# A change to a kernel

A Trainium2 kernel in raw Bass. Each change is traced through the code before it is run; then its result is given, and at the end why.

## The inputs

From the reference program:

~~~python
kernel_name = 'mk_xattn_ffn_d2_seqx_r8_d050d2'
~~~

The reference program's inputs, by name, type and shape:

~~~text
x: float32 [16, 128, 128]
ctx_1024: float32 [16, 128, 128]
fside_BxSx4_0: float32 [16, 128, 4]
L0_xattn_Wq: float32 [1024, 128]
L0_xattn_bq: float32 [1024]
L0_xattn_Wk: float32 [1024, 128]
L0_xattn_bk: float32 [1024]
L0_xattn_Wv: float32 [1024, 128]
L0_xattn_bv: float32 [1024]
L0_xattn_Wo: float32 [128, 1024]
L0_xattn_bo: float32 [128]
L0_xattn_Wg: float32 [16, 8]
L0_xattn_bg: float32 [16]
L0_ffn_w1: float32 [512, 128]
L0_ffn_b1: float32 [512]
L0_ffn_w2: float32 [128, 512]
L0_ffn_b2: float32 [128]
L1_xattn_igate_kernel: float32 [384, 8]
L1_xattn_igate_bias: float32 [8]
L1_xattn_fgate_kernel: float32 [384, 8]
L1_xattn_fgate_bias: float32 [8]
L1_ffn_router_w: float32 [128, 16]
L1_ffn_gate_w: float32 [16, 128, 64]
L1_ffn_up_w: float32 [16, 128, 64]
L1_ffn_down_w: float32 [16, 64, 128]
L1_ffn_shared_gate_w: float32 [128, 128]
L1_ffn_shared_up_w: float32 [128, 128]
L1_ffn_shared_down_w: float32 [128, 128]
~~~

## The kernel

This version passes the check below. Parts that the changes do not touch are left out, as marked.

~~~python
from contextlib import ExitStack
import math
import concourse.bass as bass
from concourse import mybir
F32 = mybir.dt.float32
BF16 = mybir.dt.bfloat16
F16 = mybir.dt.float16
# ... lines 8 to 14 stand in the diff
DK = 64
HD = H0 * DK
CH = HD // P
# ... lines 18 to 25 left out
H1 = 8
HW1 = P // H1
GH1 = H1 // 2
STACK = 3 * HW1
# ... lines 30 to 35 left out
ROUND = 1.5 * 2.0 ** 23
# ... lines 37 to 40 left out
W_UP = 64.0
# ... lines 42 to 44 left out
def after(eng, sem, value):
    if isinstance(value, int) and value <= 0:
        return
    eng.wait_ge(sem, value)
class Order:
    def __init__(self, sem):
        self.eng, self.sem, self.n = None, sem, 0
    def on(self, eng):
        self.eng = eng
        return self
    def add(self, ins):
        self.n += 1
        ins.then_inc(self.sem, 1)
    def sync(self):
        self.eng.wait_ge(self.sem, self.n)
    def then(self, ins):
        self.add(ins)
        self.sync()
# ... lines 63 to 73 left out
def build(nc, T, out, stage):
    ctx = ExitStack()
    with ctx:
        def sb(name, shape, dt=F32, where=ctx):
            return where.enter_context(nc.sbuf_tensor(name, shape, dt))
        x_sb = sb("x_sb", [P, B, P])
        ctx_sb = sb("ctx_sb", [P, B, P])
        ctxT2 = sb("ctxT2", [P, 2, B, P], F16)
        ident = sb("ident", [P, P])
        identb = sb("identb", [P, P], BF16)
        bnst = sb("bnst", [P, B, 6])
        mv = sb("mv", [P, B, 2])
        rstd = sb("rstd", [P, B])
        steps = dict(dve=Order(ctx.enter_context(nc.semaphore("dve_order"))),
                     pool=Order(ctx.enter_context(nc.semaphore("pool_order"))),
                     asked=ctx.enter_context(nc.semaphore("sqrt_asked")),
                     shift=sb("ln_shift", [P, B]),
                     shift_ready=ctx.enter_context(nc.semaphore("ln_shift_ready")),
                     dve_xn=ctx.enter_context(nc.semaphore("dve_xn")),
                     act_xn=ctx.enter_context(nc.semaphore("act_xn")),
                     given=ctx.enter_context(nc.semaphore("sqrt_given")),
                     spent=[])
        later = dict(
# ... lines 97 to 103 left out
            q2=sb("q2", [P, FC, P], BF16),
            moe_w=sb("moe_w", [P, 3, NC, P]),
            rw=sb("rw", [P, E1]),
# ... lines 107 to 112 stand in the diff
            moe_lo=ctx.enter_context(nc.semaphore("moe_lo")),
            q_ready=ctx.enter_context(nc.semaphore("ffn_q_ready")),
        )
        for_attention = ExitStack()
        with for_attention:
            attention_phases(nc, T, sb, for_attention, x_sb, ctx_sb, ctxT2, ident, identb, bnst, mv, rstd,
                             later, steps)
        with ExitStack() as for_mlstm:
            ahead = dict(
                kS=sb("kS", [P, GH1, B, P], F16, for_mlstm),
                rowW=sb("rowW", [P, B // 4, H1, P], BF16, for_mlstm),
                rowX=sb("rowX", [P, B // 4, H1, P], BF16, for_mlstm),
                kS_in=for_mlstm.enter_context(nc.semaphore("ml_kS_in")),
                rows_set=for_mlstm.enter_context(nc.semaphore("ml_rows_set")),
# ... lines 127 to 133 stand in the diff
                                ahead)
        if stage >= 4:
            with ExitStack() as scope:
                moe_phase(nc, sb, scope, x_sb, ident, identb, bnst, mv, rstd, steps, later, out)
        else:
            s_out = ctx.enter_context(nc.semaphore("s_out"))
            with nc.Block() as block:
                @block.sync
                def _(sp):
                    sp.dma_start(out.rearrange("b s d -> s b d"), x_sb[:]).then_inc(s_out, 16)
                    sp.wait_ge(s_out, 16)
def attention_phases(nc, T, sb, scope, x_sb, ctx_sb, ctxT2, ident, identb, bnst, mv, rstd, later, steps):
# ... lines 146 to 169 left out
def prepare_phase(nc, T, sb, scope, x_sb, ctx_sb, ctxT2, ident, identb, bnst, mv, rstd, steps,
                  xT2, wT2, woT, kron2, spin, spun, biasT, bo_row, beta, alpha, gamma, least2,
                  arg, turns, whole, wave, emb2, vx2):
    def sem(name):
        steps["spent"].append(nc.alloc_semaphore(name=name))
        return steps["spent"][-1]
    raw = sb("raw", [P, 4, CH, P], F32, scope)
    xn = sb("xn", [P, B, P], F32, scope)
    box = sb("box", [P, B, 4], F32, scope)
    place = sb("place", [P, B, 4], F32, scope)
# ... lines 180 to 221 left out
        sem(n) for n in ("x_in", "ctx_in", "wo_in", "box_in", "wgh_in", "bias_in"))
    w_in = [sem(f"w{k}_in") for k in range(3)]
    ident_ready, ones_ready, delta_ready = sem("ident_ready"), sem("ones_ready"), sem("delta_ready")
    lnshift_ready, xn_dve, xn_act, xn_pool = (
        sem(n) for n in ("lnshift_ready", "xn_dve", "xn_act", "xn_pool"))
    boxes_ready, repeat_ready, kinds_ready, beta_psum, beta_ready, picked_psum, picked_read, sizes_ready = (
        sem(n) for n in ("boxes_ready", "repeat_ready", "kinds_ready", "beta_psum", "beta_ready", "picked_psum", "picked_read", "sizes_ready"))
    tr_psum, hi_ready, lo_ready, wo_ready = sem("tr_psum"), sem("hi_ready"), sem("lo_ready"), sem("wo_ready")
    dist_ready, square_ready, clip_ready, log_ready, frac_ready, wave_ready, emb_hi, bias_psum, biasT_ready, bo_psum = (
        sem(n) for n in ("dist_ready", "square_ready", "clip_ready", "log_ready", "frac_ready", "wave_ready",
                         "emb_hi", "bias_psum", "biasT_ready", "bo_psum"))
    phase_ready, sizes_psum, angle_ready, rounds_ready, spin_ready, spin_floor, spin_hi_ready, spin2_ready = (
        sem(n) for n in ("phase_ready", "sizes_psum", "angle_ready", "rounds_ready", "spin_ready", "spin_floor",
                         "spin_hi_ready", "spin2_ready"))
    wider_ready, wider_psum, mix_read, mix2_ready, mixer_ready, spun_psum, spun_hi_ready, spun_ready, wgp_ready = (
        sem(n) for n in ("wider_ready", "wider_psum", "mix_read", "mix2_ready", "mixer_ready", "spun_psum",
                         "spun_hi_ready", "spun_ready", "wgp_ready"))
    XN_ACT, XN_POOL = 1, 1
    XN_DVE = 4 - XN_ACT - XN_POOL
    def halves(n):
# ... lines 242 to 259 left out
    with nc.Block() as block:
        @block.sync
        def _(sp):
            sp.dma_start(box[:], T["fside_BxSx4_0"].rearrange("b s c -> s b c")).then_inc(box_in, 16)
            sp.dma_start(x_sb[:], T["x"].rearrange("b s d -> s b d")).then_inc(x_in, 16)
            sp.dma_start(ctx_sb[:], T["ctx_1024"].rearrange("b s d -> s b d")).then_inc(ctx_in, 16)
            for k, name in enumerate(("L0_xattn_Wq", "L0_xattn_Wk", "L0_xattn_Wv")):
                sp.dma_start(raw[:, k], T[name].rearrange("(c p) d -> p c d", p=P)).then_inc(w_in[k], 16)
            sp.dma_start(raw[:, 3], T["L0_xattn_Wo"].rearrange("p (c d) -> p c d", d=P)).then_inc(wo_in, 16)
        @block.scalar
        def _(act):
            act.dma_start(wgh[:, 0:8], T["L0_xattn_Wg"]).then_inc(wgh_in, 16)
            with nc.allow_non_contiguous_dma(reason="16 words of bg, once"):
                act.dma_start(wgh[:, 8:9], T["L0_xattn_bg"].rearrange("(h o) -> h o", o=1)).then_inc(wgh_in, 16)
# ... lines 274 to 290 left out
            def evacuate(n):
                act.wait_ge(tr_psum, n + 1)
                hi, _, up = halves(n)
                nc.scalar.activation(hi, psT[:, n % 3], ACT.Copy, scale=up).then_inc(hi_ready, 1)
            def evacuate_wo(n):
                act.wait_ge(tr_psum, n + 1)
                nc.scalar.activation(woT[:, 4 * n - 56:4 * n - 52], psT[:, n % 3], ACT.Copy,
                                     scale=1.0 / W_UP).then_inc(wo_ready, 1)
# ... lines 299 to 307 left out
            nc.scalar.activation(rstd[:], rstd[:], ACT.Sqrt).then_inc(steps["given"], 1)
# ... lines 309 to 318 left out
            for t in range(4):
                b = 4 * t + 3
                nc.scalar.activation(xn[:, b], x_sb[:, b], ACT.Identity, bias=lnshift[:, b:b + 1],
                                     scale=rstd[:, b:b + 1]).then_inc(xn_act, 1)
# ... lines 323 to 340 left out
        def _(pool):
# ... lines 342 to 355 left out
            pool.dma_start(bo_in[:], T["L0_xattn_bo"].rearrange("(o n) -> o n", o=1)
                           .to_broadcast([P, P])).then_inc(bias_in, 16)
# ... lines 358 to 382 left out
        def _(dve):
# ... lines 384 to 473 left out
            def low_half(n):
                dve.wait_ge(hi_ready, n + 1)
                hi, lo, up = halves(n)
# ... lines 477 to 616 left out
def attention_loop(nc, T, sb, scope, x_sb, ctxT2, identb, ident, bnst, mv, later, steps,
                   xT2, wT2, woT, kron2, spin, spun, biasT, bo_row, beta, alpha, gamma, least2,
                   arg, turns, whole, wave, emb2, vx2):
    def sem(name):
        return scope.enter_context(nc.semaphore(name))
# ... lines 622 to 630 left out
    def bank(name):
        return scope.enter_context(nc.psum_tensor(name, [P, HG, P], F32))
# ... lines 633 to 638 left out
        sem(n) for n in ("qp_psum", "q_ready", "kp_psum", "k_ready", "vp_psum", "vhi_ready", "v_ready"))
    max_psum, negmax_ready, score_psum, prob_ready, geo_psum, gprob_ready, gphi_ready, gplo_ready = (
        sem(n) for n in ("max_psum", "negmax_ready", "score_psum", "prob_ready", "geo_psum", "gprob_ready",
                         "gphi_ready", "gplo_ready"))
    pv_psum, rsum_ready, att_ready, attT_psum, attT_ready, op_psum, x1_ready, stat_ready = (
        sem(n) for n in ("pv_psum", "rsum_ready", "att_ready", "attT_psum", "attT_ready", "op_psum",
                         "x1_ready", "stat_ready"))
    dist_ready, square_ready, clip_ready, log_ready, turns_ready, whole_ready, frac_ready = (
        sem(n) for n in ("geo_dist_ready", "geo_square_ready", "geo_clip_ready", "geo_log_ready", "geo_turns_ready", "geo_whole_ready",
                         "geo_frac_ready"))
# ... lines 649 to 663 left out
    with nc.Block() as block:
# ... lines 665 to 710 left out
        def _(pe):
            mm_ = nc.tensor.matmul
# ... lines 713 to 857 left out
        def _(act):
# ... lines 859 to 898 left out
            def exponentials(b, u):
                act.wait_ge(score_psum, UN * b + u + 1)
                after(act, gprob_ready, UN * b + u - 1)
                nc.scalar.activation(prob[:, u % 2], psS[u % 2][:], ACT.Exp,
                                     scale=DK ** -0.5 / W_UP ** 2).then_inc(prob_ready, 1)
# ... lines 904 to 945 left out
        def _(dve):
            v = nc.vector
            def neg_max(b, u):
                dve.wait_ge(max_psum, UN * b + u + 1)
                after(dve, score_psum, UN * b + u - 1)
                v.tensor_reduce(negmax[:, u % 2], psM[u % 2][:], AX.X, ALU.max, negate=True).then_inc(negmax_ready, 1)
# ... lines 952 to 971 left out
            def v_lo(b, par, half):
                dve.wait_ge(vhi_ready, 2 * b + half + 1)
                v.tensor_tensor(vx2[:, par, 1, 8 * half:8 * half + 8, 0:DK],
                                aux[half][:].rearrange("p a m -> p (a m)").rearrange("p (h e) -> p h e", e=DK),
                                vx2[:, par, 0, 8 * half:8 * half + 8, 0:DK], ALU.subtract).then_inc(v_ready, 1)
            def residual(b):
                dve.wait_ge(op_psum, b + 1)
                dve.wait_ge(x_biased, 4)
                v.tensor_tensor(x_sb[:, b], x_sb[:, b], aux[0][:, 0], ALU.add).then_inc(x1_ready, 1)
                dve.wait_ge(x1_ready, b + 1)
                v.bn_stats(bnst[:, b], x_sb[:, b]).then_inc(stat_ready, 1)
                v.tensor_reduce(later["rowmax"][:, b], x_sb[:, b], AX.X, ALU.max).then_inc(max_ready, 1)
# ... lines 984 to 999 left out
            def fraction(g, par):
                dve.wait_ge(whole_ready, g - 1)
                dve.wait_ge(turns_ready, g - 1)
                v.scalar_tensor_tensor(out=flat(whole[:, par]), in0=flat(whole[:, par]), scalar=ROUND,
                                       in1=flat(turns[:, par]), op0=ALU.subtract,
                                       op1=ALU.subtract).then_inc(frac_ready, 1)
# ... lines 1006 to 1078 left out
def expert_halves(later):
    found = []
    for k in range(3):
        found.append((later["moe_w"][:, k].rearrange("p c d -> p (c d)"),
                      later["moe_w2"][:, k, 0].rearrange("p c d -> p (c d)"),
                      later["moe_w2"][:, k, 1].rearrange("p c d -> p (c d)")))
    found.append((later["rw"][:], later["rw2"][:, 0], later["rw2"][:, 1]))
    return found
# ... lines 1087 to 1089 left out
def layernorm_all(v, steps, count, order, dve, first, bnst, mv, rstd, eps=LN_EPS):
    aggregate(v, order, mv, bnst, range(first, B))
    order.sync()
    v.tensor_scalar(rstd[:], mv[:, :, 1], eps, None, ALU.add).then_inc(steps["asked"], 1)
    dve.wait_ge(steps["given"], count)
    order.then(v.reciprocal(rstd[:], rstd[:]))
    v.scalar_tensor_tensor(out=steps["shift"][:], in0=mv[:, :, 0], scalar=-1.0, in1=rstd[:], op0=ALU.mult,
                           op1=ALU.mult).then_inc(steps["shift_ready"], 1)
ACT_XN = 1
def dve_normalises(v, steps, t, xn, x_sb, mv, rstd):
    for b in range(4 * t, 4 * t + 4 - ACT_XN):
        v.tensor_scalar(xn[:, b], x_sb[:, b], mv[:, b, 0:1], rstd[:, b:b + 1],
                        ALU.subtract, ALU.mult).then_inc(steps["dve_xn"], 1)
def act_normalises(nc, act, steps, phase, xn, x_sb, rstd):
    act.wait_ge(steps["shift_ready"], phase)
    for b in range(B):
        if b % 4 >= 4 - ACT_XN:
            nc.scalar.activation(xn[:, b], x_sb[:, b], ACT.Identity, bias=steps["shift"][:, b:b + 1],
                                 scale=rstd[:, b:b + 1]).then_inc(steps["act_xn"], 1)
def wait_normalised(pe, steps, phase, t):
# ... lines 1110 to 1123 stand in the diff
    def sem(name):
        return scope.enter_context(nc.semaphore(name))
    q1, q2, b1, b2, ws, q_ready = (later[k] for k in ("q1", "q2", "b1", "b2", "ws", "q_ready"))
# ... lines 1127 to 1131 left out
    xn = sb("xn2", [P, B, P], F32, scope)
# ... lines 1133 to 1137 left out
    top = sb("top", [P, 2], F32, scope)
    topall = sb("topall", [P, 2], F32, scope)
# ... lines 1140 to 1142 left out
    round_ = sb("round_", [P, 1], F32, scope)
    psT = [scope.enter_context(nc.psum_tensor(f"psFT{i}", [P, TG, P], F32)) for i in range(2)]
    psW = scope.enter_context(nc.psum_tensor("psFW", [P, FC, 2 * P], BF16))
    psH = [scope.enter_context(nc.psum_tensor(f"psFH{i}", [P, TG * P], F32)) for i in range(2)]
# ... lines 1147 to 1154 stand in the diff
                         "ffn_sc1_ready"))
    hr_ready, hq_ready, y_psum, sc2_ready, row_psum, row_ready, y_done = (
        sem(n) for n in ("ffn_hr_ready", "ffn_hq_ready", "ffn_y_psum", "ffn_sc2_ready", "ffn_row_psum",
                         "ffn_row_ready", "ffn_y_done"))
# ... lines 1159 to 1186 stand in the diff
            nc.scalar.activation(rstd[:], rstd[:], ACT.Sqrt).then_inc(steps["given"], 1)
            act.wait_ge(qT_psum, 1)
            nc.scalar.copy(q1T[:], psW[:, :, 0:P]).then_inc(qT_ready, 1)
            act_normalises(nc, act, steps, 1, xn, x_sb, rstd)
            act.wait_ge(qT_psum, 2)
            nc.scalar.copy(q2T[:], psW[:, :, 0:P]).then_inc(qT_ready, 1)
            act.wait_ge(inv_ready, 1)
            for t in range(NT):
                act.wait_ge(xT_psum, t + 1)
                if t >= 2:
                    act.wait_ge(xq_ready, t - 1)
# ... lines 1198 to 1206 left out
            act.wait_ge(inv_ready, 2)
            for t in range(NT):
                for c in range(BY_ACT[t]):
                    nc.scalar.activation(hid[:, t, c], hid[:, t, c], ACT.Identity, bias=round_[:, 0:1],
                                         scale=inv[:, 1:2]).then_inc(hr_ready, 1)
            act.wait_ge(later["moe_in"], 16 * 7)
            for raw, hi, _ in expert_halves(later):
                nc.scalar.activation(hi, raw, ACT.Copy, scale=W_UP).then_inc(later["moe_hi"], 1)
        @block.vector
        def _(dve):
# ... lines 1217 to 1227 stand in the diff
            order.then(v.tensor_tensor(rowmax, rowmax, rstd[:], ALU.mult))
            v.tensor_reduce(top[:, 0:1], rowmax, AX.X, ALU.max).then_inc(top_ready, 1)
            for t in range(NT):
                dve_normalises(v, steps, t, xn, x_sb, mv, rstd)
                if t == 0:
                    scales(0)
            def quant_bias(bias, sc, rc):
                order.then(v.reciprocal(rc, sc))
                order.then(v.tensor_tensor(bias, bias, rc, ALU.mult))
                order.then(v.tensor_scalar(bias, bias, ROUND, None, ALU.add))
                order.then(v.tensor_scalar(bias, bias, ROUND, None, ALU.subtract))
                order.then(v.tensor_tensor(bias, bias, sc, ALU.mult))
            for t in range(NT):
                dve.wait_ge(xf_ready, t + 1)
                order.then(v.tensor_scalar(xf[:, t % 2], xf[:, t % 2], 255.0, ROUND, ALU.min, ALU.add))
                v.tensor_scalar(xq[:, TG * t:TG * t + TG].rearrange("p b d -> p (b d)"), xf[:, t % 2], ROUND,
                                None, ALU.subtract).then_inc(xq_ready, 1)
# ... lines 1245 to 1248 left out
            for n in range(NT * FC):
                dve.wait_ge(hid_ready, n + 1)
                order.add(v.tensor_reduce(hmax[:, n:n + 1], hid[:, n // FC, n % FC], AX.X, ALU.max))
            order.sync()
            v.tensor_reduce(top[:, 1:2], hmax[:], AX.X, ALU.max).then_inc(top_ready, 1)
            scales(1)
            def rounded(t):
                for c in range(BY_ACT[t], FC):
                    order.add(v.tensor_scalar(hid[:, t, c], hid[:, t, c], inv[:, 1:2], ROUND, ALU.mult, ALU.add))
            def whole(t):
                order.sync()
                dve.wait_ge(hr_ready, sum(BY_ACT[:t + 1]))
                v.tensor_scalar(hq[:, t], hid[:, t], ROUND, 255.0, ALU.subtract, ALU.min).then_inc(hq_ready, 1)
            def scaled(t):
# ... lines 1263 to 1268 stand in the diff
                    order.add(v.bn_stats(bnst[:, b], x_sb[:, b]))
            rounded(0)
            order.then(v.tensor_scalar(sc2[:, 0:1], ws[:, FC:], step[:, 1:2], None, ALU.mult))
# ... lines 1272 to 1276 left out
            v.tensor_copy(row2[:], psR[:]).then_inc(row_ready, 1)
            rounded(1)
            whole(1)
            rounded(2)
            whole(2)
# ... lines 1282 to 1297 stand in the diff
                    pe.wait_ge(qT_ready, k)
# ... lines 1299 to 1304 stand in the diff
                    pe.wait_ge(xf_ready, t - 1)
                for j in range(TG):
                    mm = nc.tensor.transpose(psT[t % 2][:, j], xn[:, TG * t + j], ident[:])
                mm.then_inc(xT_psum, 1)
            pe.wait_ge(qT_ready, 2)
            for t in range(NT):
                pe.wait_ge(xq_ready, t + 1)
                for c in range(FC):
                    n = FC * t + c
                    if n >= 2:
# ... lines 1315 to 1320 stand in the diff
            mm.then_inc(row_psum, 1)
            for t in range(NT):
                pe.wait_ge(hq_ready, t + 1)
                if t >= 2:
                    pe.wait_ge(y_ready, t - 1)
                for j in range(TG):
                    for c in range(FC):
                        mm = mm_(psY[t % 2][:, j], hq[:, t, c, j * P:(j + 1) * P], q2T[:, c],
                                 start=(c == 0), stop=(c == FC - 1))
                mm.then_inc(y_psum, 1)
def mlstm_phase(nc, T, sb, scope, x_sb, ctx_sb, ctxT2, ident, identb, bnst, mv, rstd, steps, later, ahead):
    G = 2
    GH = H1 // G
    VW = HW1 + 1
    RING = 3
    PARTS = ((0, 0), (0, 1), (1, 0))
    def sem(name):
# ... lines 1338 to 1346 stand in the diff
    zeros = sb("zeros", [P, P], F32, scope)
    ones = sb("ones", [P, P], F32, scope)
    csum = sb("csum", [P, P], F32, scope)
# ... lines 1350 to 1355 left out
    eguard = sb("eguard", [P, B, H1], F32, scope)
    future = sb("future", [P, P], BF16, scope)
    qS = sb("qS", [P, GH, B, P], F16, scope)
    kS, rowW, rowX = ahead["kS"], ahead["rowW"], ahead["rowX"]
    v2 = sb("v2", [P, 2, B, H1, VW], F16, scope)
    decay = sb("decay", [P, G, GH, P], F32, scope)
    cmat = sb("cmat", [P, 2, G, GH, P], F32, scope)
    cmat2 = sb("cmat2", [P, 2, 2, G, GH, P], F16, scope)
    num = sb("num", [P, B, H1, VW], F32, scope)
    square = sb("square", [P, 2, H1, HW1], F32, scope)
# ... lines 1366 to 1372 stand in the diff
        return 4 * (b % 4) + b // 4
    def row_of(a, k, row):
        at = 32 * k + row
        return a[at:at + 1].rearrange("o b h q -> o (b h) q")
    with ExitStack() as prep, nc.Block() as block:
        psT = [prep.enter_context(nc.psum_tensor(f"psMT{i}", [P, 4, P], F32)) for i in range(2)]
# ... lines 1379 to 1385 stand in the diff
        abs_ready, soft_ready, gain_ready, guard_ready, guard_psum, eg_ready, vhi_ready = (
            sem(n) for n in ("ml_abs_ready", "ml_soft_ready", "ml_gain_ready", "ml_guard_ready",
# ... lines 1388 to 1401 stand in the diff
                for part in range(NSPLIT):
                    sp.dma_start(row_of(rowX, k, part), peak3[32 * k:32 * k + 32, part]).then_inc(peak_in[k], 16)
        @block.gpsimd
        def _(pool):
# ... lines 1406 to 1408 left out
            order.add(g.memset(v2[:, 0, :, :, HW1:], 1.0))
            order.add(g.memset(v2[:, 1, :, :, HW1:], 0.0))
            order.sync()
            order.add(g.affine_select(out=future[:], in_=future[:], compare_op=ALU.is_gt, fill=0.0,
                                      base=0, pattern=[[-1, P]], channel_multiplier=1))
# ... lines 1414 to 1419 stand in the diff
            order.then(g.tensor_copy(gain3[:, 1], gain_left[:]))
            order.then(g.tensor_tensor(gain_left[:], gain_left[:], gain3[:, 1], ALU.subtract))
            g.tensor_copy(gain3[:, 2], gain_left[:]).then_inc(gain_parts, 1)
            pool.wait_ge(gain_parts, 1)
            for k in range(4):
                for part in range(NSPLIT):
                    pool.dma_start(row_of(rowW, k, NSPLIT + part),
                                   gain3[32 * k:32 * k + 32, part]).then_inc(gain_in[k], 16)
        @block.scalar
        def _(act):
            act.wait_ge(steps["asked"], 3)
            nc.scalar.activation(rstd[:], rstd[:], ACT.Sqrt).then_inc(steps["given"], 1)
            nc.scalar.preload_act_table(ACT.Exp)
            act_normalises(nc, act, steps, 2, xn, x_sb, rstd)
            for t in range(4):
                act.wait_ge(qT_psum, t + 1)
                nc.scalar.copy(qT2[:, 0, 4 * t:4 * t + 4], psT[t % 2][:]).then_inc(qhi_ready, 1)
            nc.scalar.copy(v2[:, 0, :, :, 0:HW1],
                           ctx_sb[:].rearrange("p b (h e) -> p b h e", h=H1)).then_inc(vhi_ready, 1)
# ... lines 1439 to 1444 left out
            nc.scalar.activation(eguard[:].rearrange("p b h -> p (b h)"), psE[:], ACT.Exp,
                                 scale=-1.0).then_inc(eg_ready, 1)
        @block.vector
# ... lines 1448 to 1471 stand in the diff
                                       in1=gb[:, k].unsqueeze(1).to_broadcast([P, B, H1]), op0=ALU.mult,
                                       op1=ALU.add).then_inc(gates_ready, 1)
            dve.wait_ge(gatesT_psum, 1)
# ... lines 1475 to 1478 left out
            order.then(v.tensor_tensor(low[:], low[:], soft[:], ALU.subtract))
            order.then(v.tensor_tensor_scan(csum[:], ones[:], low[:], 0.0, ALU.mult, ALU.add))
            v.tensor_tensor(gain[:], psF[:, 0], csum[:], ALU.subtract).then_inc(gain_ready, 1)
# ... lines 1482 to 1484 left out
            dve.wait_ge(guard_ready, 1)
            for part in range(NSPLIT):
                v.tensor_copy(peak3[:, part], peak[:]).then_inc(parts_ready, 1)
# ... lines 1488 to 1496 stand in the diff
                    pe.wait_ge(qlo_ready, t - 1)
# ... lines 1498 to 1511 stand in the diff
                mm = nc.tensor.transpose(psF[:, k], gates[:, k].rearrange("p b h -> p (b h)"), ident[:])
            mm.then_inc(gatesT_psum, 1)
            pe.wait_ge(guard_ready, 1)
            nc.tensor.transpose(psE[:], guard[:], ident[:]).then_inc(guard_psum, 1)
    with ExitStack() as loop, nc.Block() as block:
        psA = [loop.enter_context(nc.psum_tensor(f"psMA{i}", [P, GH, P], F32)) for i in range(RING)]
        psS = [loop.enter_context(nc.psum_tensor(f"psMS{i}", [P, GH, P], F32)) for i in range(RING)]
        psN = [loop.enter_context(nc.psum_tensor(f"psMN{i}", [P, H1, VW], F32)) for i in range(2)]
# ... lines 1520 to 1522 left out
        sq_ready, ms_ready, x_ready, y_ready = (sem(n) for n in ("ml_sq_ready", "ml_ms_ready", "ml_x_ready",
# ... lines 1524 to 1527 left out
        def _(pool):
            for b in range(B):
                for g in range(G):
                    pool.wait_ge(chi_ready, G * b + g + 1)
                    nc.gpsimd.tensor_tensor(cmat2[:, b % 2, 1, g], cmat[:, b % 2, g], cmat2[:, b % 2, 0, g],
                                            ALU.subtract).then_inc(clo_ready, 1)
            for t in range(4):
                bs = slice(4 * t, 4 * t + 4)
                pool.wait_ge(y_ready, t + 1)
                nc.gpsimd.tensor_tensor(x_sb[:, bs], x_sb[:, bs], xn[:, bs], ALU.add).then_inc(x_ready, 1)
        @block.tensor
        def _(pe):
            mm_ = nc.tensor.matmul
            def exponents(b):
                at = 32 * (b % 4)
# ... lines 1543 to 1550 left out
                for g in range(G):
                    n = G * b + g
                    for j in range(GH):
                        mm = mm_(psA[n % RING][:, j], rowW[at:at + 2 * NSPLIT, b // 4, 2 * j + g],
                                 rowX[at:at + 2 * NSPLIT, b // 4, 2 * j + g], start=False, stop=(j == GH - 1),
                                 skip_group_check=True)
                    mm.then_inc(a_psum, 1)
            def scores(b):
                after(pe, c_ready, G * b + 1 - RING + 1)
                for j in range(GH):
                    for g in range(G):
                        at = 64 * g
                        mm = mm_(psS[(G * b + g) % RING][:, j], kS[at:at + STACK, j, b], qS[at:at + STACK, j, b],
                                 start=True, stop=True)
                        if j == GH - 1:
                            mm.then_inc(s_psum, 1)
            def values(b):
                pe.wait_ge(clo_ready, G * b + G)
                after(pe, n_ready, b - 1)
                for h in range(H1):
                    for c_part, v_part in PARTS:
                        mm = mm_(psN[b % 2][:, h], cmat2[:, b % 2, c_part, h % 2, h // 2], v2[:, v_part, b, h],
# ... lines 1573 to 1579 stand in the diff
                scores(b)
                if b >= 1:
                    values(b - 1)
# ... lines 1583 to 1608 left out
        def _(dve):
# ... lines 1610 to 1623 left out
            def mean_squares(b):
                dve.wait_ge(sq_ready, b + 1)
                v.tensor_reduce(msq[:, b], square[:, b % 2], AX.X, ALU.add).then_inc(ms_ready, 1)
# ... lines 1627 to 1649 left out
            v.tensor_scalar(tmp[:], tmp[:], 1.0 / HW1, 1e-6, ALU.mult, ALU.add).then_inc(steps["asked"], 1)
# ... lines 1651 to 1653 left out
            def statistics(t):
                dve.wait_ge(x_ready, t + 1)
                for b in range(4 * t, 4 * t + 4):
                    order.add(v.bn_stats(bnst[:, b], x_sb[:, b]))
            for t in range(4):
                bs = slice(4 * t, 4 * t + 4)
                v.tensor_tensor(xn[:, bs].rearrange("p b (h e) -> p b h e", h=H1), num[:, bs, :, 0:HW1],
                                factor[:, bs].unsqueeze(3).to_broadcast([P, 4, H1, HW1]),
                                ALU.mult).then_inc(y_ready, 1)
# ... lines 1663 to 1667 left out
def moe_phase(nc, sb, scope, x_sb, ident, identb, bnst, mv, rstd, steps, later, out):
    TG = 4
    NT = B // TG
# ... lines 1671 to 1674 left out
    PARTS = ((0, 0), (0, 1), (1, 0))
    def sem(name):
        return scope.enter_context(nc.semaphore(name))
    w2 = later["moe_w2"]
    rw2 = later["rw2"]
    xn = sb("xn4", [P, B, P], F32, scope)
# ... lines 1681 to 1697 left out
    psC = [scope.enter_context(nc.psum_tensor(f"psEC{i}", [P, TG * P], F32)) for i in range(BANKS)]
# ... lines 1699 to 1701 left out
    psR = psC[0][:, 0:B * E1].rearrange("p (b e) -> p b e", b=B)
    const_ready, xT_psum, xhi_ready, xlo_ready, r_psum, shifted, exp_ready = (
        sem(n) for n in ("moe_const_ready", "moe_xT_psum", "moe_xhi_ready", "moe_xlo_ready", "moe_r_psum",
                         "moe_shifted", "moe_exp_ready"))
# ... lines 1706 to 1708 left out
    gu_psum, g_ready, prod_ready, c_psum, inter_ready, hi_ready, lo_ready, down_done, y_ready, stored = (
        sem(n) for n in ("moe_gu_psum", "moe_g_ready", "moe_prod_ready", "moe_c_psum", "moe_inter_ready",
                         "moe_hi_ready", "moe_lo_ready", "moe_down_done", "moe_y_ready", "moe_stored"))
# ... lines 1712 to 1726 left out
    with nc.Block() as block:
        @block.sync
        def _(sp):
            for t in range(NT):
                sp.wait_ge(y_ready, NT + t + 1)
                sp.dma_start(out[TG * t:TG * t + TG].rearrange("b s d -> s b d"),
                             x_sb[:, TG * t:TG * t + TG]).then_inc(stored, 16)
            sp.wait_ge(stored, 16 * NT)
        @block.gpsimd
        def _(pool):
# ... lines 1737 to 1750 left out
            def low(t):
                pool.wait_ge(hi_ready, t + 1)
                nc.gpsimd.tensor_tensor(inter2[:, t, 1], inter[:, t], inter2[:, t, 0],
                                        ALU.subtract).then_inc(sh_lo, 1)
            def residual(t, copied):
                pool.wait_ge(y_copied, copied)
                nc.gpsimd.tensor_tensor(rows(x_sb, t), rows(x_sb, t), rows(xn, t), ALU.add).then_inc(y_ready, 1)
# ... lines 1758 to 1764 left out
            for t in range(NT - 1):
                pool.wait_ge(y_ready, NT + t)
                residual(t, NT + t + 1)
        @block.scalar
        def _(act):
            act.wait_ge(steps["asked"], 5)
            nc.scalar.activation(rstd[:], rstd[:], ACT.Sqrt).then_inc(steps["given"], 1)
# ... lines 1772 to 1777 left out
            nc.scalar.activation(prob[:], rest[:], ACT.Exp, scale=1.0 / W_UP).then_inc(exp_ready, 1)
# ... lines 1779 to 1786 left out
            def copy_y(bank, t):
                nc.scalar.activation(rows(xn, t), bank[:], ACT.Copy, scale=W_UP ** -2).then_inc(y_copied, 1)
# ... lines 1789 to 1795 left out
            def gate(n, e):
# ... lines 1797 to 1838 left out
        def _(dve):
# ... lines 1840 to 1904 left out
            xs = flat(rows(x_sb, NT - 1))
# ... lines 1906 to 1908 left out
        def _(pe):
            mm_ = nc.tensor.matmul
# ... lines 1911 to 2018 left out
~~~

## The check

Each version is built for the chip and then run in the instruction-level simulator with its race detector on. The run must end, and the outputs must be finite and agree with the reference within bounds. A version can fail by a data race, a semaphore race, a deadlock, NaN or inf, wrong values, a read of memory that it has not written, or a refusal by the build. The simulator fills memory that was never written with NaN and refuses most reads of bytes that still belong to an earlier tile.

## Change 1, to the kernel above

~~~diff
--- before.py
+++ after.py
@@ -8,7 +8,6 @@
 ALU = mybir.AluOpType
 ACT = mybir.ActivationFunctionType
 AX = mybir.AxisListType
-RMAX = bass.bass_isa.ReduceOp.max
 P = 128
 B = 16
 H0 = 16
@@ -107,6 +106,9 @@
             moe_w2=sb("moe_w2", [P, 3, 2, NC, P], F16),
             rw2=sb("rw2", [P, 2, E1], F16),
             rowmax=sb("rowmax", [P, B, 1]),
+            gk=sb("gk", [P, 3, 2, H1]),
+            gb=sb("gb", [P, 2, H1]),
+            gate_in=ctx.enter_context(nc.semaphore("gate_in")),
             ffn_in=ctx.enter_context(nc.semaphore("ffn_in")),
             moe_in=ctx.enter_context(nc.semaphore("moe_in")),
             moe_hi=ctx.enter_context(nc.semaphore("moe_hi")),
@@ -127,7 +129,7 @@
             )
             if stage >= 2:
                 with ExitStack() as scope:
-                    ffn_phase(nc, sb, scope, x_sb, ctxT2, ident, identb, bnst, mv, rstd, steps, later, ahead)
+                    ffn_phase(nc, T, sb, scope, x_sb, ctxT2, ident, identb, bnst, mv, rstd, steps, later, ahead)
             if stage >= 3:
                 with ExitStack() as scope:
                     mlstm_phase(nc, T, sb, scope, x_sb, ctx_sb, ctxT2, ident, identb, bnst, mv, rstd, steps, later,
@@ -1110,14 +1112,13 @@
     groups = B // 4 * (phase - 1) + t + 1
     pe.wait_ge(steps["dve_xn"], (4 - ACT_XN) * groups)
     pe.wait_ge(steps["act_xn"], ACT_XN * groups)
-def stack_parts(eng, dest, halves, order, sem):
+def stack_part(eng, dest, halves, place, part, sem):
     for c in range(GH1):
         for a in range(2):
             row = HW1 * (2 * c + a)
-            for s, part in enumerate(order):
-                at = 64 * a + HW1 * s
-                eng.dma_start(dest[at:at + HW1, c], halves[row:row + HW1, part]).then_inc(sem, 16)
-def ffn_phase(nc, sb, scope, x_sb, ctxT2, ident, identb, bnst, mv, rstd, steps, later, ahead):
+            at = 64 * a + HW1 * place
+            eng.dma_start(dest[at:at + HW1, c], halves[row:row + HW1, part]).then_inc(sem, 16)
+def ffn_phase(nc, T, sb, scope, x_sb, ctxT2, ident, identb, bnst, mv, rstd, steps, later, ahead):
     TG = 4
     NT = B // TG
     BY_ACT = (2, 2, 2, FC)
@@ -1147,8 +1148,8 @@
     psY = [scope.enter_context(nc.psum_tensor(f"psFY{i}", [P, TG, P], F32)) for i in range(2)]
     psR = scope.enter_context(nc.psum_tensor("psFR", [P, 2, P], F32))
     y_ready = sem("ffn_y_ready")
-    top_ready, topall_ready, inv_ready, qT_psum, qT_ready, b2_added = (
-        sem(n) for n in ("ffn_top_ready", "ffn_topall_ready", "ffn_inv_ready", "ffn_qT_psum", "ffn_qT_ready",
+    top_ready, top_psum, inv_ready, qT_psum, qT_ready, b2_added = (
+        sem(n) for n in ("ffn_top_ready", "ffn_top_psum", "ffn_inv_ready", "ffn_qT_psum", "ffn_qT_ready",
                          "ffn_b2_added"))
     xT_psum, xf_ready, xq_ready, h_psum, hid_ready, sc1_ready = (
         sem(n) for n in ("ffn_xT_psum", "ffn_xf_ready", "ffn_xq_ready", "ffn_h_psum", "ffn_hid_ready",
@@ -1159,28 +1160,25 @@
     with nc.Block() as block:
         @block.sync
         def _(sp):
-            stack_parts(sp, ahead["kS"], ctxT2, (0, 0, 1), ahead["kS_in"])
+            gk, gb, w_in = later["gk"], later["gb"], later["gate_in"]
+            for k, name in enumerate(("L1_xattn_igate", "L1_xattn_fgate")):
+                with nc.allow_non_contiguous_dma(reason="small gate weights, once"):
+                    sp.dma_start(gk[:, :, k], T[name + "_kernel"].rearrange("(s p) h -> p s h", p=P)).then_inc(w_in, 16)
+                sp.dma_start(gb[:, k], T[name + "_bias"].rearrange("(o h) -> o h", o=1)
+                             .to_broadcast([P, H1])).then_inc(w_in, 16)
+            for place, part in enumerate((0, 0, 1)):
+                stack_part(sp, ahead["kS"], ctxT2, place, part, ahead["kS_in"])
         @block.gpsimd
         def _(pool):
             order = steps["pool"].on(pool)
-            order.add(nc.gpsimd.memset(round_[:], ROUND))
-            for k in range(2):
-                pool.wait_ge(top_ready, k + 1)
-                order.sync()
-                nc.gpsimd.partition_all_reduce(topall[:, k:k + 1], top[:, k:k + 1], P, RMAX).then_inc(topall_ready, 1)
-                if k == 0:
-                    nc.gpsimd.memset(ahead["rowW"][:], -1.0).then_inc(ahead["rows_set"], 1)
-                    nc.gpsimd.memset(ahead["rowX"][:], 1.0).then_inc(ahead["rows_set"], 1)
+            pool.wait_ge(xq_ready, NT)
+            nc.gpsimd.memset(ahead["rowW"][:], -1.0).then_inc(ahead["rows_set"], 1)
+            nc.gpsimd.memset(ahead["rowX"][:], 1.0).then_inc(ahead["rows_set"], 1)
             pool.wait_ge(row_ready, 1)
             for t in range(NT):
                 xs = x_sb[:, TG * t:TG * t + TG]
                 nc.gpsimd.tensor_tensor(xs, xs, row2[:, 1].unsqueeze(1).to_broadcast([P, TG, P]),
                                         ALU.add).then_inc(b2_added, 1)
-            for t in range(NT):
-                xs = x_sb[:, TG * t:TG * t + TG]
-                pool.wait_ge(b2_added, t + 1)
-                pool.wait_ge(y_ready, t + 1)
-                nc.gpsimd.tensor_tensor(xs, xs, xn[:, TG * t:TG * t + TG], ALU.add).then_inc(y_done, 1)
         @block.scalar
         def _(act):
             act.wait_ge(steps["asked"], 2)
@@ -1217,11 +1215,13 @@
             v = nc.vector
             order = steps["dve"].on(dve)
             def scales(k):
-                dve.wait_ge(topall_ready, k + 1)
+                dve.wait_ge(top_psum, k + 1)
+                order.then(v.tensor_reduce(topall[:, k:k + 1], psR[:, 0], AX.X, ALU.max))
                 order.then(v.tensor_scalar(step[:, k:k + 1], topall[:, k:k + 1], Q_EPS, 1.0 / 255.0,
                                            ALU.max, ALU.mult))
                 order.then(v.reciprocal(inv[:, k:k + 1], step[:, k:k + 1]))
                 v.engine_nop().then_inc(inv_ready, 1)
+            order.add(v.memset(round_[:], ROUND))
             layernorm_all(v, steps, 2, order, dve, B - 1, bnst, mv, rstd)
             rowmax = later["rowmax"][:].rearrange("p b o -> p (b o)")
             order.then(v.tensor_tensor(rowmax, rowmax, mv[:, :, 0], ALU.subtract))
@@ -1263,6 +1263,11 @@
                 dve.wait_ge(y_psum, t + 1)
                 v.tensor_tensor(xn[:, TG * t:TG * t + TG], psY[t % 2][:],
                                 row2[:, 0].unsqueeze(1).to_broadcast([P, TG, P]), ALU.mult).then_inc(y_ready, 1)
+            def residual(t):
+                dve.wait_ge(b2_added, t + 1)
+                dve.wait_ge(y_ready, t + 1)
+                xs = x_sb[:, TG * t:TG * t + TG]
+                v.tensor_tensor(xs, xs, xn[:, TG * t:TG * t + TG], ALU.add).then_inc(y_done, 1)
             def statistics(t):
                 dve.wait_ge(y_done, t + 1)
                 for b in range(TG * t, TG * t + TG):
@@ -1282,16 +1287,21 @@
             dve.wait_ge(row_ready, 1)
             scaled(0)
             whole(3)
-            for t in range(NT):
-                if t:
-                    scaled(t)
-                    statistics(t - 1)
+            residual(0)
+            for t in range(1, NT):
+                scaled(t)
+                statistics(t - 1)
+                residual(t)
             order.sync()
             aggregate(v, order, mv, bnst, range(B - TG))
             statistics(NT - 1)
         @block.tensor
         def _(pe):
             mm_ = nc.tensor.matmul
+            def widest(k):
+                pe.wait_ge(top_ready, k + 1)
+                mm_(psR[:, 0], top[:, k:k + 1].to_broadcast([P, P]), ident[:], start=True,
+                    stop=True).then_inc(top_psum, 1)
             for k, q in enumerate((q1, q2)):
                 pe.wait_ge(q_ready, k + 1)
                 if k:
@@ -1299,6 +1309,8 @@
                 for c in range(FC):
                     mm = nc.tensor.transpose(psW[:, c, 0:P], q[:, c], identb[:])
                 mm.then_inc(qT_psum, 1)
+                if k == 0:
+                    widest(0)
             for t in range(NT):
                 wait_normalised(pe, steps, 1, t)
                 if t >= 2:
@@ -1315,6 +1327,7 @@
                         pe.wait_ge(hid_ready, n - 1)
                     mm_(psH[n % 2][:], q1T[:, c], xq[:, TG * t:TG * t + TG], start=True,
                         stop=True).then_inc(h_psum, 1)
+            widest(1)
             pe.wait_ge(sc2_ready, 1)
             for k in range(2):
                 mm = mm_(psR[:, k], sc2[:, k:k + 1].to_broadcast([P, P]), ident[:], start=True, stop=True)
@@ -1338,9 +1351,8 @@
         return scope.enter_context(nc.semaphore(name))
     xn = sb("xn3", [P, B, P], F32, scope)
     qT2 = sb("qT2", [P, 2, B, P], F16, scope)
-    gk = sb("gk", [P, 3, 2, H1], F32, scope)
+    gk, gb = later["gk"], later["gb"]
     gk2 = sb("gk2", [P, 2, 3, 2 * H1], F16, scope)
-    gb = sb("gb", [P, 2, H1], F32, scope)
     gates = sb("gates", [P, 2, B, H1], F32, scope)
     low = sb("low", [P, P], F32, scope)
     soft = sb("soft", [P, P], F32, scope)
@@ -1366,7 +1378,7 @@
     msq = sb("msq", [P, B, H1], F32, scope)
     factor = sb("factor", [P, B, H1], F32, scope)
     tmp = sb("tmp3", [P, B, H1], F32, scope)
-    qS_in = sem("ml_qS_in")
+    qS_in, qS_lo_in = sem("ml_qS_in"), sem("ml_qS_lo_in")
     peak_in = [sem(f"ml_peak_in{k}") for k in range(4)]
     gain_in = [sem(f"ml_gain_in{k}") for k in range(4)]
     def place(b):
@@ -1379,7 +1391,7 @@
         psI = prep.enter_context(nc.psum_tensor("psMI", [P, B, 2, H1], F32))
         psF = prep.enter_context(nc.psum_tensor("psMF", [P, 2, P], F32))
         psE = prep.enter_context(nc.psum_tensor("psME", [P, P], F32))
-        w_in, parts_ready, gain_parts = sem("ml_w_in"), sem("ml_parts_ready"), sem("ml_gain_parts")
+        parts_ready, gain_parts = sem("ml_parts_ready"), sem("ml_gain_parts")
         qT_psum, qhi_ready, qlo_ready, gk_ready, gate_psum, gates_ready, gatesT_psum = (
             sem(n) for n in ("ml_qT_psum", "ml_qhi_ready", "ml_qlo_ready", "ml_gk_ready", "ml_gate_psum",
                              "ml_gates_ready", "ml_gatesT_psum"))
@@ -1388,14 +1400,9 @@
                              "ml_guard_psum", "ml_eg_ready", "ml_vhi_ready"))
         @block.sync
         def _(sp):
-            for k, name in enumerate(("L1_xattn_igate", "L1_xattn_fgate")):
-                with nc.allow_non_contiguous_dma(reason="small gate weights, once"):
-                    sp.dma_start(gk[:, :, k], T[name + "_kernel"].rearrange("(s p) h -> p s h", p=P)).then_inc(w_in, 16)
-                sp.dma_start(gb[:, k], T[name + "_bias"].rearrange("(o h) -> o h", o=1)
-                             .to_broadcast([P, H1])).then_inc(w_in, 16)
             sp.wait_ge(qhi_ready, 4)
-            sp.wait_ge(qlo_ready, 4)
-            stack_parts(sp, qS, qT2, (0, 1, 0), qS_in)
+            stack_part(sp, qS, qT2, 0, 0, qS_in)
+            stack_part(sp, qS, qT2, 2, 0, qS_in)
             sp.wait_ge(parts_ready, NSPLIT)
             sp.wait_ge(ahead["rows_set"], 2)
             for k in range(4):
@@ -1414,6 +1421,8 @@
             pool.wait_ge(vhi_ready, 1)
             order.add(g.tensor_tensor(v2[:, 1, :, :, 0:HW1], ctx_sb[:].rearrange("p b (h e) -> p b h e", h=H1),
                                       v2[:, 0, :, :, 0:HW1], ALU.subtract))
+            pool.wait_ge(qlo_ready, 4)
+            stack_part(pool, qS, qT2, 1, 1, qS_lo_in)
             pool.wait_ge(gain_ready, 1)
             order.then(g.tensor_copy(gain3[:, 0], gain[:]))
             order.then(g.tensor_tensor(gain_left[:], gain[:], gain3[:, 0], ALU.subtract))
@@ -1448,24 +1457,20 @@
         def _(dve):
             v = nc.vector
             order = steps["dve"].on(dve)
+            dve.wait_ge(later["gate_in"], 16 * 4)
+            flat_gk = gk[:].rearrange("p s k h -> p s (k h)")
+            order.then(v.tensor_scalar(gk2[:, 0], flat_gk, W_UP, None, ALU.mult))
+            v.scalar_tensor_tensor(out=gk2[:, 1], in0=flat_gk, scalar=W_UP, in1=gk2[:, 0], op0=ALU.mult,
+                                   op1=ALU.subtract).then_inc(gk_ready, 1)
             layernorm_all(v, steps, 3, order, dve, B - 4, bnst, mv, rstd)
             for t in range(4):
                 dve_normalises(v, steps, t, xn, x_sb, mv, rstd)
             order.add(v.memset(zeros[:], 0.0))
             order.add(v.memset(ones[:], 1.0))
-            dve.wait_ge(w_in, 16 * 4)
-            flat_gk = gk[:].rearrange("p s k h -> p s (k h)")
-            order.then(v.tensor_scalar(gk2[:, 0], flat_gk, W_UP, None, ALU.mult))
-            v.scalar_tensor_tensor(out=gk2[:, 1], in0=flat_gk, scalar=W_UP, in1=gk2[:, 0], op0=ALU.mult,
-                                   op1=ALU.subtract).then_inc(gk_ready, 1)
             for t in range(4):
                 dve.wait_ge(qhi_ready, t + 1)
                 v.tensor_tensor(qT2[:, 1, 4 * t:4 * t + 4], psT[t % 2][:], qT2[:, 0, 4 * t:4 * t + 4],
                                 ALU.subtract).then_inc(qlo_ready, 1)
-            for n, (raw, hi, lo) in enumerate(expert_halves(later)):
-                dve.wait_ge(later["moe_hi"], n + 1)
-                v.scalar_tensor_tensor(out=lo, in0=raw, scalar=W_UP, in1=hi, op0=ALU.mult,
-                                       op1=ALU.subtract).then_inc(later["moe_lo"], 1)
             dve.wait_ge(gate_psum, 1)
             for k in range(2):
                 v.scalar_tensor_tensor(out=gates[:, k], in0=psI[:, :, k], scalar=1.0 / W_UP,
@@ -1488,9 +1493,23 @@
                 dve.wait_ge(parts_ready, part + 1)
                 if part < NSPLIT - 1:
                     order.then(v.tensor_tensor(peak[:], peak[:], peak3[:, part], ALU.subtract))
+            for n, (raw, hi, lo) in enumerate(expert_halves(later)):
+                dve.wait_ge(later["moe_hi"], n + 1)
+                v.scalar_tensor_tensor(out=lo, in0=raw, scalar=W_UP, in1=hi, op0=ALU.mult,
+                                       op1=ALU.subtract).then_inc(later["moe_lo"], 1)
         @block.tensor
         def _(pe):
             mm_ = nc.tensor.matmul
+            def gate_products(b, s, src):
+                for x_part, w_part in PARTS:
+                    mm = mm_(psI[:, place(b)].rearrange("p k h -> p (k h)"), src[:, x_part, b], gk2[:, w_part, s],
+                             start=(b == 0 and s == 1 and x_part + w_part == 0),
+                             stop=(b == B - 1 and s == 0 and x_part == 1), skip_group_check=True)
+                return mm
+            pe.wait_ge(gk_ready, 1)
+            for b in range(B):
+                for s in (1, 2):
+                    gate_products(b, s, ctxT2)
             for t in range(4):
                 wait_normalised(pe, steps, 2, t)
                 if t >= 2:
@@ -1498,14 +1517,9 @@
                 for j in range(4):
                     mm = nc.tensor.transpose(psT[t % 2][:, j], xn[:, 4 * t + j], ident[:])
                 mm.then_inc(qT_psum, 1)
-            pe.wait_ge(gk_ready, 1)
             pe.wait_ge(qlo_ready, 4)
             for b in range(B):
-                for s, src in enumerate((ctxT2, ctxT2, qT2)):
-                    for x_part, w_part in PARTS:
-                        mm = mm_(psI[:, place(b)].rearrange("p k h -> p (k h)"), src[:, x_part, b],
-                                 gk2[:, w_part, (1, 2, 0)[s]], start=(b == 0 and s == 0 and x_part + w_part == 0),
-                                 stop=(b == B - 1 and s == 2 and x_part == 1), skip_group_check=True)
+                mm = gate_products(b, 0, qT2)
             mm.then_inc(gate_psum, 1)
             pe.wait_ge(gates_ready, 2)
             for k in range(2):
@@ -1573,7 +1587,8 @@
                                  start=(h == 0 and c_part + v_part == 0), stop=(h == H1 - 1 and c_part == 1),
                                  skip_group_check=True)
                 mm.then_inc(n_psum, 1)
-            pe.wait_ge(qS_in, 16 * 6 * GH)
+            pe.wait_ge(qS_in, 16 * 4 * GH)
+            pe.wait_ge(qS_lo_in, 16 * 2 * GH)
             pe.wait_ge(ahead["kS_in"], 16 * 6 * GH)
             for b in range(B):
                 exponents(b)
~~~

### Trace

1. Hunks in order.
   - `RMAX` is dropped.
   - `gk`, `gb` and semaphore `gate_in` join `later`. `T` goes to `ffn_phase`.
   - `stack_parts` becomes `stack_part(eng, dest, halves, place, part, sem)`.
   - `topall_ready` becomes `top_psum`.
   - FFN SP loads the gate weights and then `kS`.
   - FFN Pool loses the `round_` memset, the all-reduces and the residual adds. It sets `rowW`/`rowX` after `xq_ready` reaches NT.
   - DVE gains the `round_` memset, a reduce of `psR[:, 0]` and `residual`.
   - PE gains `widest(0)` and `widest(1)` into `psR[:, 0]`.
   - mLSTM: `gk`/`gb` are aliases. `qS` is filled by SP (`qS_in`) and Pool (`qS_lo_in`). The `gk2` work comes first on DVE, the expert low halves last. The `psI` products split into s = 1, 2 before the transposes and s = 0 after. The waits become 4*GH and 2*GH.

2. Name `RMAX`. The only printed use was `partition_all_reduce(..., P, RMAX)`, which is removed. Any use in a left-out line cannot be judged here.

3. New buffers. `gk` is 3*2*8*4 = 192 bytes per partition and `gb` 64. The total cannot be formed from the printed lines, and the growth is small. Semaphores: one more outer, and in mLSTM `ml_w_in` leaves as `ml_qS_lo_in` enters.

4. Gate weight loads. Four DMAs with 16 each make 64. DVE waits `later["gate_in"], 16 * 4` before any read of `gk` or `gb`. Does sharing one semaphore hurt? Only an intermediate value is ambiguous. 64 is the full sum, so all four have landed. The storage outlives the FFN scope, so loads still in flight at the block's end land in their own bytes. No dtype changes on this HWDGE queue.

5. `kS`. Each `stack_part` issues 4*2 = 8 DMAs. Places 0, 1, 2 take parts 0, 0, 1, as the old tuple did. That is 24*16 = 384, against `16 * 6 * GH` = 384 with GH = 4. Closed.

6. `widest(0)`. lhsT is `top[:, 0:1]` broadcast to [P, P] and rhs is `ident`, so out[m, n] = sum over k of top[k]*ident[k, n] = top[n] on every partition. A reduce over X then gives the global maximum on all partitions. Both operands are F32, and the later `sc2` matmul has the same form. Only column k of `top` is read, and DVE wrote it under `top_ready`. The output is 512 bytes of one bank.

7. Can PE waiting in `widest(0)` starve someone? PE has issued the q1 transposes. DVE reaches `top_ready` through `layernorm_all`, which needs ACT's Sqrt. ACT does that right after `asked` 2, before `qT_psum`. DVE's `dve_normalises` t = 0 needs nothing from PE, and `scales(0)` then waits `top_psum` 1. ACT's `qT_psum` 2 comes after its normalisation. No cycle.

8. `psR` reuse. DVE reads `psR[:, 0]` in `scales(0)` with `order.then`. `widest(1)` waits `top_ready` 2, which DVE raises after `scales(0)` has waited. The `sc2` matmuls wait `sc2_ready`, which is raised after `scales(1)`. So writes and reads alternate. Could another tensor share the bank? psT takes 2 banks, psH 2 and psY 2, each tile of [P, 4, P] F32 size being 2 KiB; psW and psR are left. Even under sharing, psW is last read by ACT for q2T, while `widest(0)` may run beside ACT's q1T copy. psW is [P, FC, 2P] BF16. With FC = 4 it fills 2 KiB exactly, and psR has its own bank; FC's value itself is in a left-out line.

9. `widest(1)` sits after all NT*FC hidden matmuls. DVE's `hmax` loop needs `hid_ready` for all n, which needs `h_psum` for all n, already issued. DVE then raises `top_ready` to 2. No cycle.

10. `round_`. `order.add(v.memset(round_[:], ROUND))` is covered by the `order.sync()` in `layernorm_all`, well before `inv_ready`. ACT reads it behind `act.wait_ge(inv_ready, 2)`; any use in lines 1198 to 1206 would sit behind `inv_ready` 1, which suffices as well.

11. FFN Pool. `xq_ready` reaches 4 without Pool now. `rows_set` still gets 2, and the mLSTM loader still waits for 2. `row_ready` follows `scales(1)`, hence all normalising reads of `x_sb`, so the `row2[:, 1]` adds do not race them.

12. DVE residuals. Trip 0: `scaled(0)`, `whole(3)`, `residual(0)` with `b2_added` 1 and `y_ready` 1. t = 1: `scaled(1)`, `statistics(0)` waiting `y_done` 1, `residual(1)`. t = 3: `scaled(3)`, `statistics(2)`, `residual(3)`. Then a sync, an aggregate of 0 to 11 and `statistics(3)` with `y_done` 4. Does PE need anything late? For t = 3 it waits `y_ready` 2 and `hq_ready` 4, both raised before `scaled(3)` waits `y_psum` 4. Pool's adds need only `row_ready`. No cycle. The add of each slice is behind Pool's completed instruction, since each Q7 core takes its instructions in order.

13. mLSTM DVE head. `gk2[:, 0]` is written with `order.then`, then `gk2[:, 1]` raises `gk_ready`. PE's wait of 1 covers both. `layernorm_all` follows with the bn_stats of 12 to 15 already counted in `order.n`, which `order.then` waited on. ACT's `asked` 3 and the shift counts are untouched.

14. Split accumulation in `psI`, 1 KiB in one bank. The first matmul issued is b = 0, s = 1, part (0, 0), with start=True. By the Trainium skill's page on PSUM, it clears the bits of the whole bank over the written quadrants, and later flagless matmuls overwrite where clear and add where set. Every place is first touched flagless after that (b = 0 by the start itself). Does a later `first_mm` in that bank clear the partial sums before the s = 0 pass? Between the passes only transposes into `psT` run, and each `psT` is a full 2 KiB bank of its own. `psF` and `psE` are written after `gates_ready` and `guard_ready`, when `psI` is finished. The partial sums survive.

15. Operands. The old `(1, 2, 0)[s]` paired ctxT2 with 1 and 2 and qT2 with 0; the new calls do the same. Stop lands on b = 15, s = 0, x_part 1, the last matmul, and `mm` holds it for `gate_psum`. `qT2` is read behind `qlo_ready` 4, each increment of which follows `qhi_ready`.

16. PE before its first transpose needs `gk_ready`, which needs only DMAs. DVE's normalisation does not need PE. No cycle.

17. `qS`. SP writes places 0 and 2 from part 0 behind `qhi_ready` 4; 16 DMAs give 256 = `16 * 4 * GH`. Pool writes place 1 from part 1 behind `qlo_ready` 4; 8 DMAs give 128 = `16 * 2 * GH`. The rows are disjoint (16*place, 64a). PE waits both full sums in the loop block. F16 to F16, no cast. Pool's wait on `qlo_ready` depends on DVE, which by then needs only ACT's `qhi_ready`; ACT needs PE, whose `psT` reuse waits on DVE. None waits on Pool there.

18. Expert low halves move to DVE's end. `moe_hi` was raised by ACT in the FFN block, so the wait passes. The four `moe_lo` increments are still made before the block ends, and no printed mLSTM line waits on them. The guard chain before them no longer waits for them.

19. Weighing. The riskiest new access is the s = 0 pass adding onto `psI` after the transposes. It closes on `start=(b == 0 and s == 1 and x_part + w_part == 0)` with `psT` in full separate banks. Next is `psR[:, 0]` reuse, closed by `pe.wait_ge(top_ready, k + 1)`. What remains are unseen lines: another `RMAX` use and SBUF totals. The forecast is a pass.

Verdict before the run: it passes the check (chance of passing: 88 in 100).

### Result

The version passed the check. It also gave the right result on a Trainium2 chip.

## Why change 1 passed

A near version failed with a data race:

~~~text
RaceCondition: Single-core race (core 0)
READ(round_) without proper synchronization with prior op WRITE(round_) which is Pool instruction #111, but this READ is only synchronized with Pool instructions through #110.
Prior Instruction I-4619 :  PL Memset out=[dt.float32@round__set:[[1, 128], [1, 1]]] mode=Const constant=1262485504  update:S[pool_order]++1
Current Instruction I-4687 : ACT Activation wait:S[ffn_inv_ready]>=2 out=[dt.float32@hid_set:[[8192, 128], [1, 512]]] in=[dt.float32@hid_set:[[8192, 128], [1, 512]], dt.float32@round__set:[[1, 128], [1, 1]], dt.float32@inv_set+1:[[2, 128], [1, 1]], 0] func=ActivationFunctionType.Identity  update:S[ffn_hr_ready]++1
~~~

From that version to this one:

~~~diff
--- before.py
+++ after.py
@@ -1172,5 +1172,4 @@
         def _(pool):
             order = steps["pool"].on(pool)
-            order.then(nc.gpsimd.memset(round_[:], ROUND))
             pool.wait_ge(xq_ready, NT)
             nc.gpsimd.memset(ahead["rowW"][:], -1.0).then_inc(ahead["rows_set"], 1)
@@ -1223,4 +1222,5 @@
                 order.then(v.reciprocal(inv[:, k:k + 1], step[:, k:k + 1]))
                 v.engine_nop().then_inc(inv_ready, 1)
+            order.add(v.memset(round_[:], ROUND))
             layernorm_all(v, steps, 2, order, dve, B - 1, bnst, mv, rstd)
             rowmax = later["rowmax"][:].rearrange("p b o -> p (b o)")
@@ -1379,5 +1379,5 @@
     factor = sb("factor", [P, B, H1], F32, scope)
     tmp = sb("tmp3", [P, B, H1], F32, scope)
-    qS_in = sem("ml_qS_in")
+    qS_in, qS_lo_in = sem("ml_qS_in"), sem("ml_qS_lo_in")
     peak_in = [sem(f"ml_peak_in{k}") for k in range(4)]
     gain_in = [sem(f"ml_gain_in{k}") for k in range(4)]
@@ -1423,5 +1423,5 @@
                                       v2[:, 0, :, :, 0:HW1], ALU.subtract))
             pool.wait_ge(qlo_ready, 4)
-            stack_part(pool, qS, qT2, 1, 1, qS_in)
+            stack_part(pool, qS, qT2, 1, 1, qS_lo_in)
             pool.wait_ge(gain_ready, 1)
             order.then(g.tensor_copy(gain3[:, 0], gain[:]))
@@ -1588,5 +1588,6 @@
                                  skip_group_check=True)
                 mm.then_inc(n_psum, 1)
-            pe.wait_ge(qS_in, 16 * 6 * GH)
+            pe.wait_ge(qS_in, 16 * 4 * GH)
+            pe.wait_ge(qS_lo_in, 16 * 2 * GH)
             pe.wait_ge(ahead["kS_in"], 16 * 6 * GH)
             for b in range(B):
~~~

The easiest place to break was `round_`, which ACT reads as `bias=round_[:, 0:1]` behind `act.wait_ge(inv_ready, 2)`. In the old kernel the Pool memset was tied in indirectly: Pool did `order.sync()` before the all-reduce, its `topall_ready` released DVE, and DVE raised `inv_ready`. The change removes the all-reduce, so a memset left on Pool has no path to ACT.

The near version shows this. It has `order.then(nc.gpsimd.memset(round_[:], ROUND))`, and the message names Pool instruction #111 as the write and the ACT Activation waiting `S[ffn_inv_ready]>=2` as the read, synchronized with Pool only through #110. Pool waits on its own `pool_order`, but that tells ACT nothing.

This version issues `order.add(v.memset(round_[:], ROUND))` on DVE. `layernorm_all` then runs `order.sync()`, and the same engine later raises `inv_ready` through `v.engine_nop()`. ACT's wait therefore covers the memset. The rule, that within a block a read on another engine needs a semaphore chain from its writer, comes from the message and the code.

The near version also put both `qS` loads on `qS_in`; this one splits them into `qS_in` and `qS_lo_in`. The message does not mention them. Whether the shared semaphore would have failed is not run.

The trace in hindsight. The forecast was right. Step 10 decided it, closing `round_` by DVE's `order.sync()` before `inv_ready`; step 19 ranked `psI` as riskiest instead. Step 17's counts hold: 8*2*16 = 256 and 8*16 = 128. Step 14's clearing argument holds on the printed flags.

Step 12 is false in "since each Q7 core takes its instructions in order": DVE's add is not a Pool instruction, and it is ordered by `dve.wait_ge(b2_added, t + 1)`. Step 18 holds: ACT's activations in the FFN block raise `moe_hi`, and `dve.wait_ge(later["moe_hi"], n + 1)` orders the reads behind them.

Step 8 assumed FC, and steps 2 and 3 rested on left-out lines; the pass settles the build doubts.

To carry over. When a change removes a cross-engine step such as an all-reduce, list every earlier write on that engine whose only path to its reader ran through the removed semaphore, constants included, and check that each has a new path.
